# A change to a kernel

A Trainium2 kernel in raw Bass. Each change is traced through the code before it is run; then its result is given, and at the end why.

## The inputs

The reference program's inputs, by name, type and shape:

~~~text
x: float32 [2, 1024, 256]
ctx_768: float32 [2, 77, 192]
L0_xattn_Wq: float32 [256, 1024]
L0_xattn_Wk: float32 [192, 1024]
L0_xattn_Wv: float32 [192, 1024]
L0_xattn_Wo: float32 [1024, 256]
L0_xattn_bo: float32 [256]
L0_ffn_Ws1: float32 [256, 128]
L0_ffn_Ws2: float32 [128, 256]
L0_ffn_W1: float32 [8, 256, 128]
L0_ffn_W2: float32 [8, 128, 256]
L0_ffn_Wr: float32 [256, 8]
~~~

## The kernel

This version passes the check below. Parts that the changes do not touch are left out, as marked.

~~~python
from contextlib import ExitStack
import concourse.bass as bass
from concourse import mybir
from concourse.alu_op_type import AluOpType as ALU
F32 = mybir.dt.float32
F32R = mybir.dt.float32r
I32 = mybir.dt.int32
ACT = mybir.ActivationFunctionType
X = mybir.AxisListType.X
P = 128
EPS = 1e-5
def live(t, tiles):
    return not isinstance(t, int) or 0 <= t < tiles
def program(nc, x, x_t, ctx_p, wq_t, wk_p, wv_p, wo, bo, ws1, ws2, w1, w2, wr, out):
    B, TQ, D = x.shape
    TK = ctx_p.shape[2] // B
    H = wo.shape[0] // P
    HG = H // 2
    WB = wk_p.shape[2] // P
    E, _, FE = w1.shape
    DCH = D // P
    BK = B * TK
    HK = H * TK
    HALF = H // 2 * TK
    KC = -(-HK // P)
    KLAST = HK - (KC - 1) * P
    TILES = B * TQ // P
    TG = TILES // 4
    NL = FE + E
    SCALE2 = float(P) ** -0.5
    assert B == 2 and FE == P and TILES % 4 == 0 and HALF <= 512 and KC == 5 and DCH == 2
    GATE_STEPS = 9
    WARM_UP = 9
    HALFP = P // 2
    assert WB == HG + 2 and HG == 4
    PB = (KC - 1) * P
    XO = PB
    LO = XO + D
    HO = LO + P
    assert PB == 512 and HO + P == 1024
    with ExitStack() as ctx:
        def sb(name, shape, dt=F32):
            return ctx.enter_context(nc.sbuf_tensor(name, shape, dt))
        def psum(name, shape):
            return ctx.enter_context(nc.psum_tensor(name, shape, F32))
        def sem(name):
            return ctx.enter_context(nc.semaphore(name))
        ctx_sb = sb("ctx_sb", [P, 2, BK])
        wqt_sb = sb("wqt_sb", [P, H, D])
        wq_mean = sb("wq_mean", [P, 2, H])
        wo_sb = sb("wo_sb", [P, H, D])
        kt_sb = sb("kt_sb", [P, H, BK])
        vt_sb = sb("vt_sb", [P, H, BK])
        ut_sb = sb("ut_sb", [P, DCH, B, HK])
        a_hi = sb("a_hi", [P, DCH, B, HK], F32R)
        a_lo = sb("a_lo", [P, DCH, B, HK], F32R)
        u_hi = sb("u_hi", [P, B, KC, D], F32R)
        u_lo = sb("u_lo", [P, B, KC, D], F32R)
        bo_sb = sb("bo_sb", [P, D])
        wsr_sb = sb("wsr_sb", [P, DCH, NL])
        wsr_c = sb("wsr_c", [P, DCH, NL])
        ws2_sb = sb("ws2_sb", [P, D])
        ws2_hi = sb("ws2_hi", [P, D], F32R)
        ws2_lo = sb("ws2_lo", [P, D], F32R)
        ident = sb("ident", [P, P])
        mean_of = sb("mean_of", [P, P])
        pow_neg = sb("pow_neg", [P, 2])
        bn1 = sb("bn1", [P, 2, 6])
        mv1 = sb("mv1", [P, 2, 2])
        var1 = sb("var1", [P, TILES])
        rstd1 = sb("rstd1", [P, TILES])
        pow_pos = sb("pow_pos", [P, TILES])
        x_sb = sb("x_sb", [P, TILES, D])
        xt_sb = sb("xt_sb", [P, DCH, B, TQ])
        xb_sb = sb("xb_sb", [P, 2, D])
        x1_sb = sb("x1_sb", [P, TILES, D])
        assert TILES == 2 * H and H * D == 2 * H * P
        wk_sb = sb("wk_sb", [P, 2, WB, P])
        wv_sb = sb("wv_sb", [P, 2, WB, P])
        y_sb = sb("y_sb", [P, TILES, D])
        xt_hi = sb("xt_hi", [P, 2, DCH, P], F32R)
        xt_lo = sb("xt_lo", [P, 2, DCH, P], F32R)
        probs = sb("probs", [P, 2, KC * P])
        pt_hi = sb("pt_hi", [P, KC * P + P], F32R)
        pt_lo = sb("pt_lo", [P, KC * P + P], F32R)
        g_sb = sb("g_sb", [P, D])
        g_last = sb("g_last", [P, D])
        x1_tr = sb("x1_tr", [P, 2, D])
        h_relu = sb("h_relu", [P, 2, FE])
        h2 = sb("h2", [P, 2, FE])
        bn2 = sb("bn2", [P, 2, 6])
        mv2 = sb("mv2", [P, 2, 2])
        var2 = sb("var2", [P, 2])
        row_max = sb("row_max", [P, 2, H])
        neg_max = sb("neg_max", [P, 2, H])
        sums = sb("sums", [P, 2, H])
        recip = sb("recip", [P, 2, H])
        top8 = sb("top8", [P, 2, 8])
        rvar2 = sb("rvar2", [P, TILES])
        rstd2 = sb("rstd2", [P, TILES])
        logits = sb("logits", [P, TILES, E])
        gap = sb("gap", [P, TILES])
        gap_s = sb("gap_s", [P, TILES])
        gap_e = sb("gap_e", [P, TILES])
        gap_d = sb("gap_d", [P, TILES])
        gate = sb("gate", [P, TILES])
        gate_any = sb("gate_any", [P, 1])
        flag = sb("flag", [1, 1], I32)
        assert E == H and DCH * FE == D
        w1_sb = wqt_sb[:, :, :].rearrange("p e (c f) -> p e c f", c=DCH)
        w2_sb = wo_sb
        gate_e = sb("gate_e", [P, E])
        gate_max = sb("gate_max", [P, 1])
        r_bn = sb("r_bn", [P, 6])
        r_mv = sb("r_mv", [P, 2])
        xt_flat = xt_sb[:, 0, :, :].rearrange("p b n -> p (b n)")
        xn = x_sb[:, 0, :]
        xnt = x_sb[:, 1, :].rearrange("p (c n) -> p c n", c=DCH)
        hr = xt_flat[:, 0:E * P].rearrange("p (e n) -> p e n", e=E)
        s_ps = psum("s_ps", [P, 4, 512])
        g_ps = psum("g_ps", [P, 1024])
        o_ps = psum("o_ps", [P, 512])
        f_ps = psum("f_ps", [P, 512])
        routed_banks = [s_ps[:, 2, :], s_ps[:, 3, :], o_ps[:, :], f_ps[:, :]]
        once_banks = [g_ps[:, 0:512], g_ps[:, 512:1024], o_ps[:, :], f_ps[:, :]]
        a_banks = [s_ps[:, i, :] for i in range(4)] + once_banks
        u_bank = {(0, 0): once_banks[0], (0, 1): once_banks[1], (1, 0): once_banks[2], (1, 1): once_banks[3]}
        last_bank = s_ps[:, 3, :]
        wmean_bank = once_banks[2]
        ctx_in, wsr_in, wo_in, bo_in = (sem(n) for n in ("ctx_in", "wsr_in", "wo_in", "bo_in"))
        wk_in = [sem(f"wk_in{i}") for i in range(2)]
        wv_in = [sem(f"wv_in{i}") for i in range(2)]
        ws2_in = sem("ws2_in")
        wq_in = [sem(f"wq_in{i}") for i in range(2)]
        xt_in = [sem(f"xt_in{i}") for i in range(4)]
        x_in = [sem(f"x_in{i}") for i in range(4)]
        y_out = sem("y_out")
        w12_in = sem("w12_in")
        const_ready = sem("const_ready")
        fill_ready = sem("fill_ready")
        wmean_ready = sem("wmean_ready")
        ws2hi_ready, ws2lo_ready = sem("ws2hi_ready"), sem("ws2lo_ready")
# ... lines 143 to 176 left out
        bn2_done, mv2_done, var2_done, rvar2_done = (sem(n) for n in ("bn2_done", "mv2_done", "var2_done", "rvar2_done"))
        f_ready = sem("f_ready")
        last_ready = sem("last_ready")
        last_logits = sem("last_logits")
        relu_done, h2_ready = sem("relu_done"), sem("h2_ready")
        top_done, logits_done = sem("top_done"), sem("logits_done")
        gap_done = sem("gap_done")
        y_ready = sem("y_ready")
        gs = sem("gs")
        r_x, r_xt, r_xtc, r_h, r_hc, r_y, r_relu, r_acc, r_out, r_dve = (sem(n) for n in ("r_x", "r_xt", "r_xtc", "r_h", "r_hc", "r_y", "r_relu", "r_acc", "r_out", "r_dve"))
        def last_columns(t):
            return P if isinstance(t, int) and t < 2 else 2 * P
        LAST = TILES - 2
        def late(t):
            return isinstance(t, int) and t >= LAST
        def pt_bank(t, par, c):
            return s_ps[:, 2 * par, (c - 2) * P:(c - 1) * P] if late(t) and c >= 2 else g_ps[:, c * P:(c + 1) * P]
        def pt_count(t, pair):
            return LAST + 2 * (t - LAST) + pair + 1 if late(t) else t + 1
        def hidden_units(t):
            return o_ps[:, 0:P] if isinstance(t, int) and t == TILES - 1 else f_ps[:, D:D + FE]
        x_rows = x.rearrange("b (n p) d -> p n b d", p=P)
        out_rows = out.rearrange("b (n p) d -> p n b d", p=P)
        xt_rows = x_t.rearrange("(c p) (b n) -> p c b n", p=P, b=B)
        y_pairs = y_sb[:, :, :].rearrange("p (n b) d -> p n b d", b=B)
        x_pairs = x_sb[:, :, :].rearrange("p (n b) d -> p n b d", b=B)
        NB = TQ // P
        GB = NB // 4
        def pairs(eng, first, last, step):
            with eng.Fori(first // 2, last // 2) as j:
                for par in range(2):
                    step(2 * j + par, par)
        def wait_apart(eng, semaphore, count):
            eng.wait_ge(const_ready, 4)
            eng.wait_ge(semaphore, count)
        block = ctx.enter_context(nc.Block())
        @block.sync
        def _(sp):
            sp.dma_start(ctx_sb[:, :, :], ctx_p).then_inc(ctx_in, 16)
            for i in range(2):
                sp.dma_start(wk_sb[:, i, :, :].rearrange("p e c -> p (e c)"), wk_p[:, i, :]).then_inc(wk_in[i], 16)
            for i in range(2):
                sp.dma_start(wv_sb[:, i, :, :].rearrange("p e c -> p (e c)"), wv_p[:, i, :]).then_inc(wv_in[i], 16)
            for i in range(2):
                sp.dma_start(wqt_sb[:, i * H // 2:(i + 1) * H // 2, :],
                             wq_t.rearrange("(h p) d -> p h d", p=P)[:, i * H // 2:(i + 1) * H // 2, :]).then_inc(wq_in[i], 16)
            def load_x_t(i):
                for c in range(DCH):
                    sp.dma_start(xt_sb[:, c, :, i * GB * P:(i + 1) * GB * P],
                                 xt_rows[:, c, :, i * GB * P:(i + 1) * GB * P]).then_inc(xt_in[i], 16)
            def load_x(i):
                for b in range(B):
                    sp.dma_start(x_pairs[:, i * GB:(i + 1) * GB, b, :], x_rows[:, i * GB:(i + 1) * GB, b, :]).then_inc(x_in[i], 16)
            load_x_t(0)
            load_x(0)
            sp.dma_start(wo_sb[:, :, :], wo.rearrange("(h p) d -> p h d", p=P)).then_inc(wo_in, 16)
            sp.dma_start(wsr_sb[:, :, 0:FE], ws1.rearrange("(c p) f -> p c f", p=P)).then_inc(wsr_in, 16)
            sp.dma_start(wsr_sb[:, :, FE:NL], wr.rearrange("(c p) e -> p c e", p=P)).then_inc(wsr_in, 16)
            sp.dma_start(bo_sb[:, :], bo.rearrange("(a d) -> a d", a=1).broadcast_to([P, D])).then_inc(bo_in, 16)
            sp.dma_start(ws2_sb[:, :], ws2).then_inc(ws2_in, 16)
            for i in range(1, 4):
                load_x_t(i)
                load_x(i)
            def keep_x1(k):
                sp.wait_ge(x1_ready, 2 * k + 2)
                sp.dma_start(x1_sb[:, bass.ds(2 * k, 2), :], x1_tr[:, :, :]).then_inc(x1_kept, 16)
            def store(k):
                sp.wait_ge(y_ready, 2 * k + 2)
                sp.dma_start(out_rows[:, k, :, :], y_sb[:, bass.ds(2 * k, 2), :]).then_inc(y_out, 16)
            keep_x1(0)
            with sp.Fori(1, NB) as k:
                keep_x1(k)
                store(k - 1)
            for b in range(B):
                sp.wait_ge(y_ready, 2 * (NB - 1) + b + 1)
                sp.dma_start(out_rows[:, NB - 1, b, :], y_sb[:, 2 * (NB - 1) + b, :]).then_inc(y_out, 16)
            sp.wait_ge(y_out, 16 * (NB + 1))
            sp.wait_ge(gs, GATE_STEPS)
            any_open = sp.value_load(flag[0:1, 0:1], min_val=0, max_val=1)
            with sp.If(any_open > 0):
                sp.dma_start(w1_sb[:, :, :, :].rearrange("p e c f -> p (e c) f"),
                             w1.rearrange("e (c p) f -> p (e c) f", p=P)).then_inc(w12_in, 16)
                sp.dma_start(w2_sb[:, :, :], w2.rearrange("e p d -> p e d")).then_inc(w12_in, 16)
                with sp.Fori(0, NB) as k:
                    sp.wait_ge(r_acc, 2 * k + 2)
                    sp.dma_start(out_rows[:, k, :, :], y_sb[:, bass.ds(2 * k, 2), :]).then_inc(r_out, 16)
                sp.wait_ge(r_out, 16 * NB)
        @block.tensor
        def _(pe):
            def context_rows(w, w_in, banks, ready):
                for i in range(2):
                    pe.wait_ge(w_in[i], 16)
                    for j in range(HG):
                        h = HG * i + j
                        pe.matmul(banks[h // 2][:, (h % 2) * BK:(h % 2 + 1) * BK], w[:, i, j, :], ctx_sb[:, 0, :],
                                  start=h % 2 == 0, stop=False)
                    for j in range(2):
                        for half in range(2):
                            h = HG * i + 2 * half + j
                            rows = slice(half * HALFP, (half + 1) * HALFP)
                            mm = pe.matmul(banks[h // 2][:, j * BK:(j + 1) * BK], w[rows, i, HG + j, :],
                                           ctx_sb[rows, 1, :], start=False, stop=j == 1)
                            if j == 1:
                                mm.then_inc(ready, 1)
            def make_a():
                for h in range(H):
                    pe.wait_ge(wq_ready, h // (H // 2) + 1)
                    if h < 4:
                        pe.wait_ge(kt_copied, h + 1)
                    else:
                        pe.wait_ge(vt_copied, h - 3)
                    for c in range(DCH):
                        mm = pe.matmul(a_banks[h][:, c * BK:(c + 1) * BK], wqt_sb[:, h, c * P:(c + 1) * P],
                                       kt_sb[:, h, :], start=True, stop=True)
                    mm.then_inc(a_ready, 1)
            def three(out_ap, hi, lo, rhs_hi, rhs_lo, first, last):
                pe.matmul(out_ap, hi, rhs_hi, start=first, stop=False)
                pe.matmul(out_ap, lo, rhs_hi, start=False, stop=False)
                return pe.matmul(out_ap, hi, rhs_lo, start=False, stop=last)
            def make_ut():
                for h in range(H):
                    if h == 0:
                        pe.wait_ge(wo_in, 16)
                        pe.wait_ge(vt_copied, H // 2)
                    pe.wait_ge(alo_ready, H // 2 + h + 1) if h < H // 2 else pe.wait_ge(ut_copied, h - H // 2 + 1)
                    if h == 2:
                        pe.wait_ge(wsr_ready, 1)
                    for c in range(DCH):
                        mm = pe.matmul(once_banks[h % 4][:, c * BK:(c + 1) * BK], wo_sb[:, h, c * P:(c + 1) * P],
                                       vt_sb[:, h, :], start=True, stop=True)
                    mm.then_inc(ut_ready, 1)
            def u_chunk(b, c, to):
                rows = P if c < KC - 1 else KLAST
                for d in range(DCH):
                    mm = pe.transpose(to[0:rows, d * P:(d + 1) * P], ut_sb[:, d, b, c * P:c * P + rows], ident[:, :])
                return mm
            def make_u(b, i):
                pe.wait_ge(ut_copied, H // 2 + 2 * max(b, i) + i + 1)
                for c in (2 * i, 2 * i + 1):
                    mm = u_chunk(b, c, u_bank[b, i][:, (c % 2) * D:(c % 2 + 1) * D])
                mm.then_inc(u_ready[b], 1)
# ... lines 318 to 344 left out
            def transposes_x1(t, par, mm):
                if live(t - 1, TILES):
                    pe.wait_ge(x1_ready, t)
                    for c in range(DCH):
                        mm = pe.transpose(g_ps[:, XO + c * P:XO + (c + 1) * P],
                                          x1_tr[:, 1 - par, c * P:(c + 1) * P], ident[:, :])
                mm.then_inc(g_done, 1)
            def ffn_rows(t):
                pe.wait_ge(ptlo_last, t + 1)
                return three(f_ps[:, 0:D], pt_hi[:, KC * P:], pt_lo[:, KC * P:], ws2_hi[:, :], ws2_lo[:, :], True, True)
            def ffn(t, par):
                pe.wait_ge(g_ready, t)
                if not isinstance(t, int) or t >= 2:
                    pe.wait_ge(logits_done, t - 1)
                if not isinstance(t, int) or t >= 3:
                    pe.wait_ge(y_ready, t - 2)
                for c in range(DCH):
                    mm = pe.matmul(f_ps[:, D:D + NL], g_sb[:, c * P:(c + 1) * P], wsr_c[:, c, :],
                                   start=c == 0, stop=c == DCH - 1)
                if live(t - 2, TILES):
                    mm = ffn_rows(t)
                mm.then_inc(f_ready, 1)
            def attention(t, par):
# ... lines 368 to 371 left out
                for c in range(KC):
# ... lines 373 to 376 left out
                    k = slice(0, P if c < KC - 1 else KLAST)
                    mm = three(o_ps[:, 0:D], pt_hi[k, c * P:(c + 1) * P], pt_lo[k, c * P:(c + 1) * P],
                               u_hi[k, par, c, :], u_lo[k, par, c, :], c == 0, c == KC - 1)
                mm.then_inc(o_ready, 1)
            def step(t, par):
                mm = transposes(t, par)
                if live(t + 2, TILES):
                    if isinstance(t, int) and t == 1:
                        parts = ((1, 0), (1, 1))
                    else:
                        parts = ((0, 0), (0, 1), (1, 0), (1, 1))
                    scores(t + 2, par, parts[:1])
                    transposes_x1(t, par, mm)
                    scores(t + 2, par, parts[1:])
                else:
                    transposes_x1(t, par, mm)
                ffn(t, par)
                attention(t, par)
            pe.wait_ge(fill_ready, 1)
            for _ in range(WARM_UP):
                pe.matmul(f_ps[:, 0:P], mean_of[:, :], mean_of[:, :], start=True, stop=True)
            pe.wait_ge(ctx_in, 16)
            context_rows(wk_sb, wk_in, [s_ps[:, g, :] for g in range(4)], kt_ready)
# ... lines 400 to 404 left out
            for c in range(DCH):
                mm = pe.matmul(wmean_bank[:, 0:NL], mean_of[:, :], wsr_sb[:, c, :], start=c == 0, stop=c == DCH - 1)
            mm.then_inc(wmean_ready, 1)
            scores(0, 0, ((1, 0), (1, 1)))
# ... lines 409 to 420 left out
            scores(3, 1, ((0, 0), (0, 1)))
            pe.wait_ge(ulo_ready[1], 1)
            attention(0, 0)
            pe.wait_ge(ulo_ready[1], 2)
            step(1, 1)
            pe.wait_ge(ws2lo_ready, 1)
            pairs(pe, 2, TILES - 2, step)
            def turned_hidden(to, x1_t):
                for c in range(DCH):
                    mm = pe.matmul(to, wsr_c[:, c, 0:FE], x1_t[:, c * P:(c + 1) * P], start=c == 0, stop=c == DCH - 1)
                mm.then_inc(f_ready, 1)
            def late_logits(t, x1_t):
                for c in range(DCH):
                    mm = pe.matmul(s_ps[:, 2 * (t % 2) + 1, 0:E], x1_t[:, c * P:(c + 1) * P], wsr_c[:, c, FE:NL],
                                   start=c == 0, stop=c == DCH - 1)
                mm.then_inc(last_logits, 1)
            def late_rows(t):
                pe.wait_ge(h2_ready, t + 1)
                pe.matmul(s_ps[:, 2 * (t % 2), 0:D], h2[:, t % 2, :], ws2_sb[:, :], start=True, stop=True).then_inc(last_ready, 1)
            transposes_x1(LAST, 0, transposes(LAST, 0))
            attention(LAST, 0)
            ffn(LAST, 0)
            transposes_x1(LAST + 1, 1, transposes(LAST + 1, 1))
            attention(LAST + 1, 1)
            pe.wait_ge(g_ready, LAST + 1)
            pe.wait_ge(logits_done, LAST)
            pe.wait_ge(y_ready, LAST - 1)
            ffn_rows(LAST + 1)
            turned_hidden(f_ps[:, D:D + P], g_sb)
            transposes_x1(TILES, 0, None)
            late_logits(LAST, g_sb)
            pe.wait_ge(g_ready, TILES)
            turned_hidden(o_ps[:, 0:P], g_last)
            late_rows(LAST)
            late_rows(LAST + 1)
            late_logits(LAST + 1, g_last)
            pe.wait_ge(gs, GATE_STEPS - 2)
            pe.matmul(o_ps[0:1, 0:1], gate_any[:, 0:1], mean_of[:, 0:1], start=True, stop=True).then_inc(gs, 1)
            pe.wait_ge(gs, GATE_STEPS)
            any_open = pe.value_load(flag[0:1, 0:1], min_val=0, max_val=1)
            with pe.If(any_open > 0):
                pe.wait_ge(w12_in, 32)
                with pe.Fori(0, TILES) as t:
                    pe.wait_ge(r_x, t + 1)
                    for c in range(DCH):
                        mm = pe.transpose(g_ps[:, c * P:(c + 1) * P], xn[:, c * P:(c + 1) * P], ident[:, :])
                    mm.then_inc(r_xt, 1)
                    pe.wait_ge(r_xtc, t + 1)
                    for e in range(E):
                        for c in range(DCH):
                            mm = pe.matmul(s_ps[:, e // 4, (e % 4) * P:(e % 4 + 1) * P], w1_sb[:, e, c, :], xnt[:, c, :],
                                           start=c == 0, stop=c == DCH - 1)
                    mm.then_inc(r_h, 1)
                    pe.wait_ge(r_hc, t + 1)
                    for e in range(E):
                        mm = pe.matmul(routed_banks[e // 2][:, (e % 2) * D:(e % 2 + 1) * D], hr[:, e, :], w2_sb[:, e, :],
                                       start=True, stop=True)
                    mm.then_inc(r_y, 1)
        @block.scalar
        def _(act):
            def copy_transposes(t, par):
                if late(t) and t < TILES:
                    for pair in range(2):
                        act.wait_ge(pt_done, pt_count(t, pair))
                        act.activation(pt_hi[:, 2 * pair * P:2 * (pair + 1) * P], (g_ps[:, 0:2 * P], s_ps[:, 2 * par, 0:2 * P])[pair],
                                       ACT.Copy).then_inc(pthi_ready, 1)
                elif live(t, TILES):
                    act.wait_ge(pt_done, t + 1)
                    act.activation(pt_hi[:, 0:PB], g_ps[:, 0:PB], ACT.Copy).then_inc(pthi_ready, 1)
                act.wait_ge(g_done, t + 1)
                if isinstance(t, int) and t == TILES:
                    act.activation(g_last[:, :], g_ps[:, XO:XO + D], ACT.Copy).then_inc(g_ready, 1)
                elif live(t - 1, TILES):
                    act.activation(g_sb[:, :], g_ps[:, XO:XO + D], ACT.Copy).then_inc(g_ready, 1)
# ... lines 495 to 497 left out
            def exps(t, par, half):
                if half == 0:
                    act.wait_ge(negmax_ready, t + 1)
                for h in range(half * H // 2, (half + 1) * H // 2):
                    e = act.activation(probs[:, par, h * TK:(h + 1) * TK],
                                       s_ps[:, 2 * par + half, (h - half * H // 2) * TK:(h - half * H // 2 + 1) * TK],
                                       ACT.Exp, bias=neg_max[:, par, h:h + 1], scale=rstd1[:, bass.ds(t, 1)],
                                       accum_out=sums[:, par, h:h + 1])
                e.then_inc(exp_done, 1)
            def relu(t, par):
                act.wait_ge(f_ready, t + 1)
                act.activation(h_relu[:, par, :], hidden_units(t), ACT.Relu).then_inc(relu_done, 1)
            def step(t, par):
                copy_transposes(t, par)
                if live(t + 1, TILES):
                    exps(t + 1, 1 - par, 1)
                if live(t - 1, TILES):
                    relu(t - 1, 1 - par)
                if live(t + 2, TILES):
                    exps(t + 2, par, 0)
            def hi_of_u(b, i):
                act.wait_ge(u_ready[b], i + 1)
                act.activation(u_hi[:, b, 2 * i:2 * i + 2, :].rearrange("p c d -> p (c d)"), u_bank[b, i][:, :], ACT.Copy).then_inc(uhi_ready[b], 1)
            for g in range(H // 2):
                act.wait_ge(kt_ready, g + 1)
                act.activation(kt_sb[:, 2 * g:2 * g + 2, :].rearrange("p h n -> p (h n)"), s_ps[:, g, 0:2 * BK],
                               ACT.Copy, scale=SCALE2).then_inc(kt_copied, 1)
            for g in range(H // 2):
                act.wait_ge(vt_ready, g + 1)
                act.activation(vt_sb[:, 2 * g:2 * g + 2, :].rearrange("p h n -> p (h n)"), once_banks[g][:, 0:2 * BK],
                               ACT.Copy).then_inc(vt_copied, 1)
            for h in range(H):
                act.wait_ge(a_ready, h + 1)
                act.activation(a_hi[:, :, :, h * TK:(h + 1) * TK],
                               a_banks[h][:, 0:DCH * BK].rearrange("p (c b k) -> p c b k", c=DCH, b=B),
                               ACT.Copy).then_inc(ahi_ready, 1)
            act.wait_ge(ws2_in, 16)
            act.activation(ws2_hi[:, :], ws2_sb[:, :], ACT.Copy).then_inc(ws2hi_ready, 1)
            exps(0, 0, 0)
            exps(0, 0, 1)
            exps(1, 1, 0)
            exps(1, 1, 1)
            for b, i in ((0, 0), (0, 1), (1, 0)):
                hi_of_u(b, i)
            act.wait_ge(ulast_ready, 1)
            act.activation(u_hi[0:KLAST, :, KC - 1, :], last_bank[0:KLAST, :].rearrange("p (b d) -> p b d", b=B),
                           ACT.Copy).then_inc(ulasthi_ready, 1)
            copy_transposes(0, 0)
            hi_of_u(1, 1)
            exps(2, 0, 0)
            step(1, 1)
            pairs(act, 2, TILES - 2, step)
            for t in range(TILES - 2, TILES + 1):
                step(t, t % 2)
            act.wait_ge(gs, 3)
            act.activation(gap_e[:, :], gap_s[:, :], ACT.Exp).then_inc(gs, 1)
            act.wait_ge(gs, GATE_STEPS)
            any_open = act.value_load(flag[0:1, 0:1], min_val=0, max_val=1)
            with act.If(any_open > 0):
                with act.Fori(0, TILES) as t:
                    act.wait_ge(r_xt, t + 1)
                    act.activation(xnt, g_ps[:, 0:D].rearrange("p (c n) -> p c n", c=DCH), ACT.Copy).then_inc(r_xtc, 1)
                    act.wait_ge(r_h, t + 1)
                    for i in range(2):
                        a = act.activation(hr[:, 4 * i:4 * i + 4, :].rearrange("p e n -> p (e n)"), s_ps[:, i, :], ACT.Relu)
                    a.then_inc(r_relu, 1)
        @block.gpsimd
        def _(pool):
            def turned_x(t, par):
                if isinstance(t, int) and t % (2 * GB) == 0:
                    pool.wait_ge(xt_in[t // (2 * GB)], 32)
                if not isinstance(t, int) or t >= 2:
                    pool.wait_ge(s_ready, t - 1)
                src = xt_sb[:, :, par, bass.ds((t // 2) * P if isinstance(t, int) else block_col(t, par), P)]
                if isinstance(t, int) and t < 2:
                    pool.tensor_copy(xt_hi[:, par, :, :], src).then_inc(xthi_first, 1)
                    pool.wait_ge(xthi_first, t + 1)
                else:
                    pool.tensor_copy(xt_hi[:, par, :, :], src).then_inc(xthi_done, 1)
                    wait_apart(pool, xthi_done, t - 1)
                pool.tensor_tensor(xt_lo[:, par, :, :], src, xt_hi[:, par, :, :].bitcast(F32), ALU.subtract).then_inc(xt_ready, 1)
            def block_col(t, par):
                return (t - par) * (P // 2)
            def rstd_first(t):
                pool.wait_ge(var1_done, t + 1)
                pool.tensor_tensor(rstd1[:, t:t + 1], var1[:, t:t + 1], pow_neg[:, 0:1], ALU.pow).then_inc(rstd1_done, 1)
            def rstd_x(i):
                pool.wait_ge(var1_done, 2 * i + 2)
                at = bass.ds(2 * i, 2)
                pool.tensor_tensor(rstd1[:, at], var1[:, at], pow_neg[:, :], ALU.pow).then_inc(rstd1_done, 1)
            def normalise(t, par, half):
                pool.wait_ge(recip_ready, 2 * t + half + 1)
                rows = probs[:, par, half * HALF:(half + 1) * HALF].rearrange("p (h k) -> p h k", k=TK)
                hs = slice(half * H // 2, (half + 1) * H // 2)
                pool.tensor_tensor(rows, rows, recip[:, par, hs].unsqueeze(2).broadcast_to([P, H // 2, TK]),
                                   ALU.mult).then_inc(probs_ready, 1)
            def residual(t, par):
                pool.tensor_tensor(xb_sb[:, par, :], x_sb[:, t, :], bo_sb[:, :], ALU.add).then_inc(xb_ready, 1)
            def step(t, par):
                normalise(t, par, 0)
                if live(t + 2, TILES):
                    turned_x(t + 2, par)
                normalise(t, par, 1)
                residual(t, par)
# ... lines 602 to 632 left out
            for t in range(TILES - 2, TILES):
                step(t, t % 2)
            for tiles, done in ((slice(0, LAST), LAST), (slice(LAST, TILES), TILES)):
                pool.wait_ge(rvar2_done, done)
                pool.tensor_tensor(rstd2[:, tiles], rvar2[:, tiles], pow_pos[:, tiles], ALU.pow).then_inc(gs, 1)
        @block.vector
        def _(dve):
            def stats_x(t, par):
                dve.bn_stats(bn1[:, par, :], x_sb[:, t, :]).then_inc(bn1_done, 1)
            def aggregate_x(t, par):
                dve.bn_aggr(mv1[:, par, :], bn1[:, par, :]).then_inc(mv1_done, 1)
            def variance_x(t, par):
                dve.wait_ge(mv1_done, t + 1)
                dve.tensor_scalar(var1[:, bass.ds(t, 1)], mv1[:, par, 1:2], EPS, None, ALU.add).then_inc(var1_done, 1)
            def stats_x1(t, par):
                dve.wait_ge(x1_ready, t + 1)
                dve.bn_stats(bn2[:, par, :], x1_tr[:, par, :]).then_inc(bn2_done, 1)
            def aggregate_x1(t, par):
                wait_apart(dve, bn2_done, t + 1)
                dve.bn_aggr(mv2[:, par, :], bn2[:, par, :]).then_inc(mv2_done, 1)
            def variance_x1(t, par):
                dve.wait_ge(mv2_done, t + 1)
                dve.tensor_scalar(var2[:, par:par + 1], mv2[:, par, 1:2], EPS, None, ALU.add).then_inc(var2_done, 1)
            def rvar_x1(t, par):
                dve.wait_ge(var2_done, t + 1)
                dve.reciprocal(rvar2[:, bass.ds(t, 1)], var2[:, par:par + 1]).then_inc(rvar2_done, 1)
            def maxima(t, par):
                dve.wait_ge(s_ready, t + 1)
                dve.tensor_reduce(row_max[:, par, :].rearrange("p (i h) -> p i h", i=2),
                                  s_ps[:, 2 * par:2 * par + 2, 0:HALF].rearrange("p i (h k) -> p i h k", k=TK),
                                  X, ALU.max).then_inc(max_done, 1)
            def neg_maxima(t, par):
                if isinstance(t, int) and t < TG:
                    dve.wait_ge(rstd1_done, t + 1)
                dve.wait_ge(max_done, t + 1)
                dve.tensor_scalar(neg_max[:, par, :], row_max[:, par, :], rstd1[:, bass.ds(t, 1)], -1.0,
                                  ALU.mult, ALU.mult).then_inc(negmax_ready, 1)
            def reciprocals(t, par, half):
                dve.wait_ge(exp_done, 2 * t + half + 1)
                hs = slice(half * H // 2, (half + 1) * H // 2)
                dve.reciprocal(recip[:, par, hs], sums[:, par, hs]).then_inc(recip_ready, 1)
            def lo_of_transposes(t, par):
                if late(t):
                    for pair in range(2):
                        at = slice(2 * pair * P, 2 * (pair + 1) * P)
                        dve.wait_ge(pthi_ready, pt_count(t, pair))
                        dve.tensor_tensor(pt_lo[:, at], (g_ps[:, 0:2 * P], s_ps[:, 2 * par, 0:2 * P])[pair], pt_hi[:, at].bitcast(F32),
                                          ALU.subtract).then_inc(ptlo_ready, 1)
                    return
                dve.wait_ge(pthi_ready, t + 1)
                dve.tensor_tensor(pt_lo[:, 0:PB], g_ps[:, 0:PB], pt_hi[:, 0:PB].bitcast(F32),
                                  ALU.subtract).then_inc(ptlo_ready, 1)
            def lo_of_last(t, par):
                dve.wait_ge(pthi_last, t + 1)
                n = last_columns(t)
                dve.tensor_tensor(pt_lo[:, PB:PB + n], g_ps[:, LO:LO + n], pt_hi[:, PB:PB + n].bitcast(F32),
                                  ALU.subtract).then_inc(ptlo_last, 1)
            def attended(t, par):
                dve.wait_ge(o_ready, t + 1)
                dve.wait_ge(xb_ready, t + 1)
                if not isinstance(t, int) or t >= 2:
                    dve.wait_ge(x1_kept, 8 * (t - par))
                dve.tensor_tensor(x1_tr[:, par, :], o_ps[:, 0:D], xb_sb[:, par, :], ALU.add).then_inc(x1_ready, 1)
            def squares(t, par):
                dve.wait_ge(relu_done, t + 1)
                dve.tensor_tensor(h2[:, par, :], hidden_units(t), h_relu[:, par, :], ALU.mult).then_inc(h2_ready, 1)
            def top_logits(t, par):
                if late(t):
                    dve.wait_ge(last_logits, t - LAST + 1)
                    rows = s_ps[:, 2 * par + 1, 0:E]
                else:
                    wait_apart(dve, f_ready, t + 1)
                    rows = f_ps[:, D + FE:D + NL]
                dve.max(top8[:, par, :], rows).then_inc(top_done, 1)
                dve.tensor_copy(logits[:, t, :], rows).then_inc(logits_done, 1)
            def logit_gap(t, par):
                dve.wait_ge(top_done, t + 1)
                dve.tensor_scalar(gap[:, bass.ds(t, 1)], top8[:, par, 1:2], top8[:, par, 0:1], None, ALU.subtract).then_inc(gap_done, 1)
            def result(t, par):
                if late(t):
                    dve.wait_ge(last_ready, t - LAST + 1)
                    rows = s_ps[:, 2 * par, 0:D]
                    x1_rows = x1_tr[:, par, :]
                else:
                    dve.wait_ge(f_ready, t + 2)
                    rows = f_ps[:, 0:D]
                    dve.wait_ge(x1_kept, 8 * (t - par) + 16)
                    x1_rows = x1_sb[:, t, :]
                dve.wait_ge(rvar2_done, t + 1)
                dve.scalar_tensor_tensor(out=y_sb[:, t, :], in0=rows, scalar=rvar2[:, bass.ds(t, 1)],
                                         in1=x1_rows, op0=ALU.mult, op1=ALU.add).then_inc(y_ready, 1)
            def step(t, par, ahead=None):
                lo_of_transposes(t, par)
                if live(t - 1, TILES):
                    stats_x1(t - 1, 1 - par)
                if ahead:
                    stats_x(t + ahead, par)
                lo_of_last(t, par)
                if live(t - 1, TILES):
                    aggregate_x1(t - 1, 1 - par)
                if ahead:
                    dve.wait_ge(bn1_done, t + ahead + 1)
                maxima(t + 2, par)
                if ahead:
                    aggregate_x(t + ahead, par)
                reciprocals(t + 1, 1 - par, 1)
                if live(t - 1, TILES):
                    variance_x1(t - 1, 1 - par)
                neg_maxima(t + 2, par)
                if ahead:
                    variance_x(t + ahead, par)
                if live(t - 1, TILES):
                    rvar_x1(t - 1, 1 - par)
                    squares(t - 1, 1 - par)
                    top_logits(t - 1, 1 - par)
                attended(t, par)
                if live(t - 1, TILES):
                    logit_gap(t - 1, 1 - par)
                if live(t - 2, TILES):
                    result(t - 2, par)
                reciprocals(t + 2, par, 0)
            def all_stats_x(t, par):
                stats_x(t, par)
                dve.wait_ge(bn1_done, t + 1)
                aggregate_x(t, par)
                variance_x(t, par)
            def lo_of_u(b, i):
                dve.wait_ge(uhi_ready[b], i + 1)
                at = (slice(None), b, slice(2 * i, 2 * i + 2), slice(None))
                dve.tensor_tensor(u_lo[at], u_bank[b, i][:, :].rearrange("p (c d) -> p c d", c=2), u_hi[at].bitcast(F32),
                                  ALU.subtract).then_inc(ulo_ready[b], 1)
            dve.memset(mean_of[:, :], 1.0 / D).then_inc(fill_ready, 1)
            dve.memset(probs[:, :, HK:KC * P], 0.0).then_inc(fill_ready, 1)
            for i in range(2):
                hs = slice(i * H // 2, (i + 1) * H // 2)
                dve.wait_ge(wq_in[i], 16)
                dve.tensor_reduce(wq_mean[:, 0, hs], wqt_sb[:, hs, :], X, ALU.add).then_inc(wqs, 1)
                dve.wait_ge(wqs, 2 * i + 1)
                dve.tensor_scalar(wq_mean[:, 1, hs], wq_mean[:, 0, hs], 1.0 / D, None, ALU.mult).then_inc(wqs, 1)
                dve.wait_ge(wqs, 2 * i + 2)
                dve.tensor_tensor(wqt_sb[:, hs, :], wqt_sb[:, hs, :],
                                  wq_mean[:, 1, hs].unsqueeze(2).broadcast_to([P, H // 2, D]), ALU.subtract).then_inc(wq_ready, 1)
            for h in range(H):
                dve.wait_ge(ahi_ready, h + 1)
                at = (slice(None), slice(None), slice(None), slice(h * TK, (h + 1) * TK))
                dve.tensor_tensor(a_lo[at], a_banks[h][:, 0:DCH * BK].rearrange("p (c b k) -> p c b k", c=DCH, b=B),
                                  a_hi[at].bitcast(F32), ALU.subtract).then_inc(alo_ready, 1)
            dve.wait_ge(x_in[0], 32)
            all_stats_x(0, 0)
            dve.wait_ge(wmean_ready, 1)
            dve.tensor_tensor(wsr_c[:, :, :], wsr_sb[:, :, :],
                              wmean_bank[:, 0:NL].unsqueeze(1).broadcast_to([P, DCH, NL]), ALU.subtract).then_inc(wsr_ready, 1)
            maxima(0, 0)
            neg_maxima(0, 0)
            all_stats_x(1, 1)
            maxima(1, 1)
            neg_maxima(1, 1)
            for h in range(H):
                dve.wait_ge(ut_ready, h + 1)
                dve.tensor_copy(ut_sb[:, :, :, h * TK:(h + 1) * TK],
                                once_banks[h % 4][:, 0:DCH * BK].rearrange("p (c b k) -> p c b k", c=DCH, b=B)).then_inc(ut_copied, 1)
                if h == 2:
                    reciprocals(0, 0, 0)
                if h == 5:
                    reciprocals(0, 0, 1)
            reciprocals(1, 1, 0)
            all_stats_x(2, 0)
# ... lines 800 to 809 left out
            neg_maxima(2, 0)
            lo_of_u(1, 1)
            all_stats_x(3, 1)
            attended(0, 0)
            all_stats_x(4, 0)
            reciprocals(2, 0, 0)
            step(1, 1, TG)
            dve.wait_ge(x_in[2], 32)
            dve.wait_ge(x_in[3], 32)
            with dve.Fori(1, (TILES - TG) // 2) as j:
                dve.wait_ge(rstd1_done, j + TG)
                for par in range(2):
                    step(2 * j + par, par, TG)
            dve.wait_ge(rstd1_done, TILES // 2 + 2)
            for t in range(TILES - 4, LAST):
                step(t, t % 2)
            for t in (LAST, LAST + 1):
                par = t % 2
                lo_of_transposes(t, par)
                if t > LAST:
                    top_logits(t - 2, par)
                    result(t - 3, 1 - par)
                    logit_gap(t - 2, par)
                lo_of_last(t, par)
                if t > LAST:
                    attended(t, par)
                stats_x1(t - 1, 1 - par)
                if t == LAST:
                    aggregate_x1(t - 1, 1 - par)
                    variance_x1(t - 1, 1 - par)
                    rvar_x1(t - 1, 1 - par)
                    reciprocals(t + 1, 1 - par, 1)
                    attended(t, par)
                    squares(t - 1, 1 - par)
            squares(LAST, 0)
            stats_x1(LAST + 1, 1)
            for part in (aggregate_x1, variance_x1, rvar_x1):
                for t in (LAST, LAST + 1):
                    part(t, t % 2)
            squares(LAST + 1, 1)
            result(LAST - 1, 1)
            for part in (result, top_logits, logit_gap):
                for t in (LAST, LAST + 1):
                    part(t, t % 2)
            dve.wait_ge(gs, 2)
            dve.wait_ge(gap_done, TILES)
            dve.tensor_tensor(gap_s[:, :], gap[:, :], rstd2[:, :], ALU.mult).then_inc(gs, 1)
            dve.wait_ge(gs, 4)
            dve.tensor_scalar(gap_d[:, :], gap_e[:, :], 1.0, None, ALU.add).then_inc(gs, 1)
            dve.wait_ge(gs, 5)
            dve.tensor_scalar(gate[:, :], gap_d[:, :], 1.0, None, ALU.is_le).then_inc(gs, 1)
            dve.wait_ge(gs, 6)
            dve.tensor_reduce(gate_any[:, :], gate[:, :], X, ALU.max).then_inc(gs, 1)
            dve.wait_ge(gs, 8)
            dve.tensor_scalar(flag[:, :], o_ps[0:1, 0:1], 0.0, None, ALU.is_gt).then_inc(gs, 1)
            dve.wait_ge(gs, GATE_STEPS)
            any_open = dve.value_load(flag[0:1, 0:1], min_val=0, max_val=1)
            with dve.If(any_open > 0):
                dve.wait_ge(x1_kept, 16 * NB)
                with dve.Fori(0, TILES) as t:
                    dve.bn_stats(r_bn[:, :], x1_sb[:, t, :]).then_inc(r_dve, 1)
                    dve.tensor_reduce(gate_max[:, :], logits[:, t, :], X, ALU.max).then_inc(r_dve, 1)
                    dve.wait_ge(r_dve, 11 * t + 2)
                    dve.tensor_scalar(gate_e[:, :], logits[:, t, :], gate_max[:, 0:1], gate[:, bass.ds(t, 1)],
                                      ALU.is_equal, ALU.mult).then_inc(r_dve, 1)
                    dve.bn_aggr(r_mv[:, :], r_bn[:, :]).then_inc(r_dve, 1)
                    dve.wait_ge(r_dve, 11 * t + 4)
                    dve.tensor_scalar(xn, x1_sb[:, t, :], r_mv[:, 0:1], rstd2[:, bass.ds(t, 1)],
                                      ALU.subtract, ALU.mult).then_inc(r_x, 1)
                    dve.wait_ge(r_relu, t + 1)
                    dve.tensor_tensor(hr[:, :, :], hr[:, :, :], hr[:, :, :], ALU.mult).then_inc(r_hc, 1)
                    dve.wait_ge(r_y, t + 1)
                    for e in range(E):
                        acc = dve.scalar_tensor_tensor(
                            out=y_sb[:, t, :], in0=routed_banks[e // 2][:, (e % 2) * D:(e % 2 + 1) * D],
                            scalar=gate_e[:, e:e + 1], in1=y_sb[:, t, :], op0=ALU.mult, op1=ALU.add)
                        if e < E - 1:
                            acc.then_inc(r_dve, 1)
                            dve.wait_ge(r_dve, 11 * t + 5 + e)
                    acc.then_inc(r_acc, 1)
    return nc
def kernel(x, ctx_768, L0_xattn_Wq, L0_xattn_Wk, L0_xattn_Wv, L0_xattn_Wo, L0_xattn_bo,
           L0_ffn_Ws1, L0_ffn_Ws2, L0_ffn_W1, L0_ffn_W2, L0_ffn_Wr):
    import numpy as np
    from concourse import bacc
    from concourse.bass_utils import run_bass_kernel_spmd
    def context_rows(c):
        return np.stack([c[:P], np.concatenate([c[P:], c[P:]])], axis=1)
    def weight_rows(w):
        halves = w.reshape(w.shape[0], 2, -1, P)
        tail = halves[P:].reshape(P // 2, 2, 2, 2, P).transpose(2, 0, 1, 3, 4).reshape(P, 2, 2, P)
        return np.concatenate([halves[:P], tail], axis=2).reshape(P, 2, -1)
# ... lines 902 to 913 left out
    ins = [nc.dram_tensor(name, a.shape, mybir.dt.from_np(a.dtype), kind="ExternalInput").ap() for name, a in arrays.items()]
    out = nc.dram_tensor("out", x.shape, mybir.dt.from_np(x.dtype), kind="ExternalOutput").ap()
    program(nc, *ins, out)
    result = run_bass_kernel_spmd(nc, [arrays], core_ids=[0])
    return result.results[0]["out"]
~~~

## The check

Each version is built for the chip and then run in the instruction-level simulator with its race detector on. The run must end, and the outputs must be finite and agree with the reference within bounds. A version can fail by a data race, a semaphore race, a deadlock, NaN or inf, wrong values, a read of memory that it has not written, or a refusal by the build. The simulator fills memory that was never written with NaN and refuses most reads of bytes that still belong to an earlier tile.

## Change 1, to the kernel above

~~~diff
--- before.py
+++ after.py
@@ -29,7 +29,7 @@
     NL = FE + E
     SCALE2 = float(P) ** -0.5
     assert B == 2 and FE == P and TILES % 4 == 0 and HALF <= 512 and KC == 5 and DCH == 2
-    GATE_STEPS = 9
+    GATE_STEPS = 7
     WARM_UP = 9
     HALFP = P // 2
     assert WB == HG + 2 and HG == 4
@@ -102,9 +102,8 @@
         gap = sb("gap", [P, TILES])
         gap_s = sb("gap_s", [P, TILES])
         gap_e = sb("gap_e", [P, TILES])
-        gap_d = sb("gap_d", [P, TILES])
         gate = sb("gate", [P, TILES])
-        gate_any = sb("gate_any", [P, 1])
+        ones = sb("ones", [P, 1])
         flag = sb("flag", [1, 1], I32)
         assert E == H and DCH * FE == D
         w1_sb = wqt_sb[:, :, :].rearrange("p e (c f) -> p e c f", c=DCH)
@@ -247,12 +246,11 @@
             with sp.Fori(1, NB) as k:
                 keep_x1(k)
                 store(k - 1)
-            for b in range(B):
-                sp.wait_ge(y_ready, 2 * (NB - 1) + b + 1)
-                sp.dma_start(out_rows[:, NB - 1, b, :], y_sb[:, 2 * (NB - 1) + b, :]).then_inc(y_out, 16)
+            sp.wait_ge(y_ready, TILES)
+            sp.dma_start(out_rows[:, NB - 1, 1, :], y_sb[:, LAST + 1, :]).then_inc(y_out, 16)
+            sp.wait_ge(gs, GATE_STEPS)
+            any_open = sp.value_load(flag[0:1, 0:1], min_val=0, max_val=P)
             sp.wait_ge(y_out, 16 * (NB + 1))
-            sp.wait_ge(gs, GATE_STEPS)
-            any_open = sp.value_load(flag[0:1, 0:1], min_val=0, max_val=1)
             with sp.If(any_open > 0):
                 sp.dma_start(w1_sb[:, :, :, :].rearrange("p e c f -> p (e c) f"),
                              w1.rearrange("e (c p) f -> p (e c) f", p=P)).then_inc(w12_in, 16)
@@ -452,12 +450,12 @@
             pe.wait_ge(g_ready, TILES)
             turned_hidden(o_ps[:, 0:P], g_last)
             late_rows(LAST)
+            late_logits(LAST + 1, g_last)
             late_rows(LAST + 1)
-            late_logits(LAST + 1, g_last)
             pe.wait_ge(gs, GATE_STEPS - 2)
-            pe.matmul(o_ps[0:1, 0:1], gate_any[:, 0:1], mean_of[:, 0:1], start=True, stop=True).then_inc(gs, 1)
+            pe.matmul(o_ps[0:1, 0:TILES], ones[:, :], gate[:, :], start=True, stop=True).then_inc(gs, 1)
             pe.wait_ge(gs, GATE_STEPS)
-            any_open = pe.value_load(flag[0:1, 0:1], min_val=0, max_val=1)
+            any_open = pe.value_load(flag[0:1, 0:1], min_val=0, max_val=P)
             with pe.If(any_open > 0):
                 pe.wait_ge(w12_in, 32)
                 with pe.Fori(0, TILES) as t:
@@ -549,10 +547,12 @@
             pairs(act, 2, TILES - 2, step)
             for t in range(TILES - 2, TILES + 1):
                 step(t, t % 2)
+            act.wait_ge(y_ready, LAST + 1)
+            act.dma_start(out_rows[:, NB - 1, 0, :], y_sb[:, LAST, :]).then_inc(y_out, 16)
             act.wait_ge(gs, 3)
             act.activation(gap_e[:, :], gap_s[:, :], ACT.Exp).then_inc(gs, 1)
             act.wait_ge(gs, GATE_STEPS)
-            any_open = act.value_load(flag[0:1, 0:1], min_val=0, max_val=1)
+            any_open = act.value_load(flag[0:1, 0:1], min_val=0, max_val=P)
             with act.If(any_open > 0):
                 with act.Fori(0, TILES) as t:
                     act.wait_ge(r_xt, t + 1)
@@ -762,6 +762,7 @@
                 dve.tensor_tensor(u_lo[at], u_bank[b, i][:, :].rearrange("p (c d) -> p c d", c=2), u_hi[at].bitcast(F32),
                                   ALU.subtract).then_inc(ulo_ready[b], 1)
             dve.memset(mean_of[:, :], 1.0 / D).then_inc(fill_ready, 1)
+            dve.memset(ones[:, :], 1.0).then_inc(fill_ready, 1)
             dve.memset(probs[:, :, HK:KC * P], 0.0).then_inc(fill_ready, 1)
             for i in range(2):
                 hs = slice(i * H // 2, (i + 1) * H // 2)
@@ -841,29 +842,28 @@
                     reciprocals(t + 1, 1 - par, 1)
                     attended(t, par)
                     squares(t - 1, 1 - par)
+            result(LAST - 1, 1)
             squares(LAST, 0)
             stats_x1(LAST + 1, 1)
             for part in (aggregate_x1, variance_x1, rvar_x1):
                 for t in (LAST, LAST + 1):
                     part(t, t % 2)
             squares(LAST + 1, 1)
-            result(LAST - 1, 1)
-            for part in (result, top_logits, logit_gap):
-                for t in (LAST, LAST + 1):
-                    part(t, t % 2)
+            top_logits(LAST, 0)
+            result(LAST, 0)
+            result(LAST + 1, 1)
+            top_logits(LAST + 1, 1)
+            for t in (LAST, LAST + 1):
+                logit_gap(t, t % 2)
             dve.wait_ge(gs, 2)
             dve.wait_ge(gap_done, TILES)
             dve.tensor_tensor(gap_s[:, :], gap[:, :], rstd2[:, :], ALU.mult).then_inc(gs, 1)
             dve.wait_ge(gs, 4)
-            dve.tensor_scalar(gap_d[:, :], gap_e[:, :], 1.0, None, ALU.add).then_inc(gs, 1)
-            dve.wait_ge(gs, 5)
-            dve.tensor_scalar(gate[:, :], gap_d[:, :], 1.0, None, ALU.is_le).then_inc(gs, 1)
+            dve.tensor_scalar(gate[:, :], gap_e[:, :], 1.0, 1.0, ALU.add, ALU.is_le).then_inc(gs, 1)
             dve.wait_ge(gs, 6)
-            dve.tensor_reduce(gate_any[:, :], gate[:, :], X, ALU.max).then_inc(gs, 1)
-            dve.wait_ge(gs, 8)
-            dve.tensor_scalar(flag[:, :], o_ps[0:1, 0:1], 0.0, None, ALU.is_gt).then_inc(gs, 1)
+            dve.tensor_reduce(flag[:, :], o_ps[0:1, 0:TILES], X, ALU.max).then_inc(gs, 1)
             dve.wait_ge(gs, GATE_STEPS)
-            any_open = dve.value_load(flag[0:1, 0:1], min_val=0, max_val=1)
+            any_open = dve.value_load(flag[0:1, 0:1], min_val=0, max_val=P)
             with dve.If(any_open > 0):
                 dve.wait_ge(x1_kept, 16 * NB)
                 with dve.Fori(0, TILES) as t:
~~~

### Trace

1. The diff, hunk by hunk.
- `GATE_STEPS` 9 to 7: every `gs` wait built on it.
- `gap_d` and `gate_any` removed; `ones` [P, 1] added in SBUF.
- SP: the two last stores become one (tile LAST+1, after `y_ready >= TILES`); the `gs` wait and `value_load` move ahead of the `y_out` wait; `max_val=P`.
- PE: `late_logits(LAST+1)` and `late_rows(LAST+1)` swap; the gate matmul becomes `ones.T @ gate` into `o_ps[0:1, 0:TILES]`.
- ACT: new store of `y_sb[:, LAST, :]` on `y_out`, after `y_ready >= LAST+1`.
- DVE: new memset of `ones`, incrementing `fill_ready`.
- DVE tail: `result(LAST-1)` moves up, `top_logits` and `result` are reordered, add and compare are fused, `flag` (I32) comes from a `tensor_reduce` max out of PSUM.

2. Numbers. HG = 4 gives H = 8, E = 8, TILES = 16, LAST = 14, NB = 8, D = 256, NL = 136.

3. The `gs` chain. Pool's two `pow` ops give 1 and 2. DVE waits 2, writes `gap_s`: 3. ACT waits 3, Exp: 4. DVE waits 4, writes `gate`: 5. PE waits `GATE_STEPS - 2` = 5, matmul: 6. DVE waits 6, writes `flag`: 7. All engines wait 7. From 3 upward each value has one producer; value 1 has no waiter. The removed waits at 5 and 8 belonged to `gap_d` and the old flag op, and no printed line still names `gap_d` or `gate_any`. The chain is sound.

4. `fill_ready`. Before: `mean_of` 1, `probs` pad 2. After: `mean_of` 1, `ones` 2, `probs` pad 3. The diff has no hunk in the left-out ranges, so no wait on `fill_ready` changes. The one printed wait, `pe.wait_ge(fill_ready, 1)`, is still met by `mean_of`. Any wait at 2 would now be met by `ones`; lines 318 to 344, 400 to 404 and 602 to 632 are left out, so whether one exists is not printed. Is the pad ordered without it? Pool's `normalise(0, 0, half)` waits on `recip_ready`, raised by DVE `reciprocals(0, 0, half)`, which comes far later in the DVE queue, behind waits on DVE's own semaphores such as `wqs`. The Trainium skill, page "PSUM — Partial Sum Buffer", states that the VectorE queue is strict FIFO. A reader of `probs` that waits on `probs_ready` therefore follows the memset. The same route covers `ones`: PE reads it after `gs >= 5`, raised by the DVE `gate` op. What remains is an unprinted risk only.

5. `y_out` count. The loop k = 1..7 runs `store(k - 1)`: 7 DMAs, 112. SP's tile 15 adds 16, ACT's tile 14 adds 16: 144 = 16·(NB+1). The single wait is for the full total, so it cannot be met before all nine DMAs land, although two queues increment it. The destinations `out_rows[:, 7, 0, :]` and `out_rows[:, 7, 1, :]` are disjoint, and tile 14 = 2·7+0 matches b = 0. The routed stores and the w1/w2 loads still follow this wait. DVE's routed writes to `y_sb[:, t]` wait on `r_y`, from PE, which waits `w12_in >= 32`, from DMAs issued after the `y_out` wait. That covers ACT's read of `y_sb[:, 14]`.

6. ACT's store: can it deadlock or fire early? `y_ready` counts `result(0..13)` = 14, `result(14)` = 15, `result(15)` = 16, in unchanged order. Waiting for 15 gives tile 14, and SP's 16 gives tile 15. ACT's preceding work is `step(16)`, ending in `relu(15)`; `result(14)` needs `squares(14)`, `late_rows(14)` and `rvar2_done >= 15`, none of which needs ACT's later Exp. No cycle forms. ACT is a legal HWDGE queue, both sides are F32, and the increment is 16.

7. `result(13, 1)` moved before `squares(14, 0)`. It waits `f_ready >= 15`, `x1_kept >= 8·12+16` = 112 and `rvar2_done >= 14`. `relu(t)` waits `f_ready >= t+1`, so `ffn(14)` gives 14 and `turned_hidden(f_ps[:, D:D+P])` gives 15, issued after `ffn_rows(15)`. That PE stretch waits on `g_ready >= 15`, `logits_done >= 14`, `y_ready >= 13` and `ptlo_last >= 16`, all raised inside the DVE loop trip t = 15, before the new position. `rvar_x1(13)` ran at t = 14. `keep_x1(6)` waits `x1_ready >= 14` and `store(4)` before it needs `y_ready >= 10`; both are earlier. All three waits can be met.

8. Does that read of `f_ps[:, 0:256]` now collide with ACT? `relu(14)` waits `f_ready >= 15` and reads `hidden_units(14)` = `f_ps[:, 256:384]`; `late` does not enter there, only t == 15 goes to `o_ps`. `f_ps` is [P, 512] fp32, 2 KiB per partition, one bank, and both reads cover all 128 partitions. In the passing order `result(13)` came after `squares(14)`, which waits `relu_done >= 15`, so ACT had left the bank. Now `result(13)` has only the waits of step 7. The last `relu_done` wait that DVE has passed is in `squares(13)`, value 14. Could another wait put `relu(14)` first? At t = 15 DVE waits on `pthi_ready`, `pthi_last`, `f_ready >= 14`, `o_ready >= 16` and `x1_ready`, and also on `xb_ready`, `x1_kept`, `const_ready`, `rvar2_done` and `top_done`, which need nothing from `relu(14)` either; the ACT increments come from `copy_transposes(15)`, which precedes `relu(14)` in `step(15)`, and `attention(15)` is issued before the matmul that makes `f_ready` 15. So none follows `relu(14)`. In the other direction, `relu(14)` waits for no `y_ready >= 14`. Both instructions are released by the same increment. The Trainium skill, page "PSUM — Partial Sum Buffer", states that a ScalarE read and a VectorE read of one bank and quadrant collide even at disjoint columns. This is an unordered pair on the `f_ps` bank on every schedule, in printed lines.

9. PE swap. `last_logits` and `last_ready` keep their own orders: 1 for tile 14, 2 for tile 15. Banks: rows(14) `s_ps` 0, logits(14) 1, rows(15) 2, logits(15) 3, each DVE read behind its wait. `late_logits(15)` reads `g_last` after `g_ready >= 16`. `late_rows(15)` needs `squares(15)`, which precedes all four DVE reads, so no cycle. `top8[:, 1]` of tile 13 was consumed by `logit_gap(13)` in the loop.

10. Gate matmul. lhsT [128, 1], rhs [128, 16], output [1, 16] with `start=True`. The `o_ps` bank's last readers, `relu(15)` and `squares(15)`, precede `gs` = 5 through `relu_done` and DVE order. Column sums are whole numbers from 0 to 128, matching `max_val=P`, and the maximum is positive exactly when a gate is open. The fused `(gap_e + 1) <= 1` is computed in fp32 as before. Whether `tensor_reduce` may write I32 from an fp32 PSUM input, the Trainium skill does not say; this stays open as a possible refusal.

11. Weighing. Semaphore counts and the new store close. The I32 reduce output and an unprinted `fill_ready` wait are possible faults only, though either would be met earlier. The fault shown by printed lines is step 8: DVE's `result(13)` and ACT's `relu(14)` read the `f_ps` bank with nothing between them. Some doubt remains whether the detector reports a read against a read. The forecast is a data race by PSUM bank conflict.

Verdict before the run: it fails with a data race (chance of passing: 24 in 100).

### Result

The version failed with a data race.

~~~text
PsumBankConflict: PSUM bank conflict (core 0): DVE READ(f_ps) and the earlier Activation READ(f_ps) both use PSUM bank 7, partitions 0-31, and nothing orders them: the earlier instruction is Activation instruction #214 and engine DVE is only synchronized with Activation instructions through #213.
Prior Instruction I-879 : ACT Activation wait:S[f_ready]>=15 out=[dt.float32@h_relu_set:[[256, 128], [1, 128]]] in=[dt.float32@f_ps_set+256:[[512, 128], [1, 128]], 0, 1, 0] func=ActivationFunctionType.Relu  update:S[relu_done]++1
Current Instruction I-1551 : DVE TensorScalarPtr wait:S[rvar2_done]>=14 out=[dt.float32@y_sb_set+3328:[[4096, 128], [1, 256]]] in=[dt.float32@f_ps_set:[[512, 128], [1, 256]], dt.float32@rvar2_set+13:[[16, 128], [1, 1]], dt.float32@x1_sb_set+3328:[[4096, 128], [1, 256]]] op0=AluOpType.mult reverse0=False op1=AluOpType.add reverse1=False apply_transpose=False is_tensor_scalar_addr=False is_scalar_tensor_tensor=True is_tensor_tensor_scan=False negate_second_output=False  update:S[y_ready]++1
~~~

## Trying a fix

Step 8 found it: Activation #214 is `relu(14)`, released by `f_ready` 15. The DVE read, with `y_sb` offset 3328 = 13·256, is `result(13)`, ordered only through #213. The moved `result(LAST - 1, 1)` must follow `squares(LAST, 0)`, whose `relu_done >= 15` supplies the order.

~~~diff
--- before.py
+++ after.py
@@ -843,6 +843,6 @@
                     attended(t, par)
                     squares(t - 1, 1 - par)
+            squares(LAST, 0)
             result(LAST - 1, 1)
-            squares(LAST, 0)
             stats_x1(LAST + 1, 1)
             for part in (aggregate_x1, variance_x1, rvar_x1):
~~~

`squares(14)` waits for `relu(14)` before DVE reaches `result(13)`, and `relu(15)` uses `o_ps`, so no later ACT read meets it on `f_ps`. `relu(14)` needs no result of tile 13, so the swap forms no cycle, and no count changes. The store on ACT, the `gs` chain and the I32 reduce lie after the stop and could still hide a fault; their printed orders and counts close, so a pass is likely. Chance of passing: 88 in 100.

The patched version passed the check.

The run confirms that the lost order was the fault and that the swap cures it; the patched version was not run on a chip. No order is added beyond what the kernel had. It gives up the place of `result(LAST - 1, 1)` ahead of `squares(LAST, 0)`, but the result still stands before `stats_x1(LAST + 1, 1)`, earlier than in the kernel. No hunk was tested alone.

## Why change 1 failed

The rule comes from the Trainium skill, page "PSUM — Partial Sum Buffer": two engines may not use one bank and quadrant at once, read against read and disjoint columns included. In the kernel, `squares(14)` with `dve.wait_ge(relu_done, t + 1)` protected `result(13)`.

On a chip, by that page, two reads that overlap raise `PSUM_COLLISION`, status 1004, and colliding reads mostly return wrong data (not run).

The trace in hindsight. Step 8 decided it.

Step 7 is false in one clause: "all raised inside the DVE loop trip t = 15" includes `g_ready >= 15`, which ACT raises in `copy_transposes(15)`; DVE raises only the other three. Step 3's "All engines wait 7" is too wide: SP, PE, ACT and DVE wait for `gs >= 7`, while Pool's program ends with its two `pow` ops and has no such wait. Neither bears on the fault.

Step 4 rested partly on left-out lines. The message settles step 11's doubt: a read against a read is reported. The patched version keeps the I32 `tensor_reduce` into `flag` and the extra `fill_ready` increment, so neither doubt, of step 10 or step 4, is a fault for the build or the simulator.

To carry over. When an access to PSUM is moved earlier in its engine's queue, list the waits of the instructions it jumps over and check whether one of them was what kept another engine out of the same bank and quadrant. Two engines that access one bank in the same quadrant, even only to read different columns, still need an order between them, by a wait of their own or through other waits.
